# A change to a kernel

A Trainium2 kernel in raw Bass for eight cores. Each change is traced through the code before it is run; then its result is given, and at the end why.

## The inputs

From the reference program:

~~~python
kernel_name = 'mk_hybrid_d1_jaxref_1024_4c5985'
~~~

The reference program's inputs, by name, type and shape, before any split over the cores:

~~~text
L0_attn_a_x: float32 [8, 2048, 1024]
L0_attn_a_w_in: float32 [3072, 1024]
L0_attn_a_b_in: float32 [3072]
L0_attn_a_w_out: float32 [1024, 1024]
L0_attn_a_b_out: float32 [1024]
L0_attn_b_ln_g: float32 [1024]
L0_attn_b_ln_b: float32 [1024]
L0_attn_b_Wq: float32 [1024, 1024]
L0_attn_b_Wkv: float32 [1024, 128]
L0_attn_b_null_kv: float32 [2, 64]
L0_attn_b_null_attn_bias: float32 [16]
L0_attn_b_pb_w0: float32 [1, 1024]
L0_attn_b_pb_b0: float32 [1024]
L0_attn_b_pb_ln0_g: float32 [1024]
L0_attn_b_pb_ln0_b: float32 [1024]
L0_attn_b_pb_w1: float32 [1024, 1024]
L0_attn_b_pb_b1: float32 [1024]
L0_attn_b_pb_ln1_g: float32 [1024]
L0_attn_b_pb_ln1_b: float32 [1024]
L0_attn_b_pb_w2: float32 [1024, 16]
L0_attn_b_pb_b2: float32 [16]
L0_attn_b_Wo: float32 [1024, 1024]
L0_attn_b_out_ln_g: float32 [1024]
L0_attn_b_out_ln_b: float32 [1024]
L0_ffn_gate_W: float32 [1024, 8]
L0_ffn_W1: float32 [8, 1024, 512]
L0_ffn_b1: float32 [8, 512]
L0_ffn_W2: float32 [8, 512, 1024]
L0_ffn_b2: float32 [8, 1024]
L0_ffn_Ws1: float32 [1024, 512]
L0_ffn_bs1: float32 [512]
L0_ffn_Ws2: float32 [512, 1024]
L0_ffn_bs2: float32 [1024]
L0_ffn_route_scale: float32 []
~~~

## The kernel

This version passes the check below. Parts that the changes do not touch are left out, as marked.

~~~python
import contextlib
import numpy as np
import concourse.bass as bass
import concourse.mybir as mybir
from concourse.bass_utils import run_bass_kernel_spmd
F32 = mybir.dt.float32
BF16 = mybir.dt.bfloat16
AF = mybir.ActivationFunctionType
Alu = mybir.AluOpType
AX = mybir.AxisListType.X
NCORES = 8
L = 2048
D = 1024
NLT = 16
NHEAD = 16
DH = 64
CSTAB = 8.0
TW = 2176
def ts(i, n=128):
    return slice(i * n, (i + 1) * n)
def build_nc():
    nc = bass.Bass("TRN2", target_bir_lowering=False)
    def din(name, shape, dtype=F32):
        return nc.dram_tensor(name, shape, dtype, kind="ExternalInput").ap()
    X = din("x", [L, D])
    WinT = din("w_inT_t", [24, 128, 8, 128])
    BinT = din("b_inT", [128, 24])
    WoutT = din("w_outT_t", [8, 128, 1024])
    BoutR = din("b_out_row", [1, D])
# ... lines 30 to 56 left out
    PbL0B = din("pb_ln0_bT", [128, 8])
    PbB1 = din("pb_b1T", [128, 8])
    PbL1G = din("pb_ln1_gT", [128, 8])
    PbL1B = din("pb_ln1_bT", [128, 8])
# ... lines 61 to 67 stand in the diff
        return nc.dram_tensor(name, shape, dtype, kind="Internal")
    WinT_b = dscr("winT_b", [24, 128, 8, 128]).ap()
    WoutT_b = dscr("woutT_b", [8, 128, 1024]).ap()
    W1_b = dscr("w1_b", [8, 128, 4, 8, 128]).ap()
    W2_b = dscr("w2_b", [8, 128, 4, 1024]).ap()
    Ws1_b = dscr("ws1_b", [128, 4, 8, 128]).ap()
    Ws2_b = dscr("ws2_b", [128, 4, 1024]).ap()
    TBLh = dscr("tbl", [NHEAD, TW])
    TBL = TBLh.ap()
# ... lines 77 to 91 stand in the diff
        "ln_aggr", "ln_copy", "ln_log", "ln_norm", "ln_rstd", "ln_stats",
        "ln_trans", "p_center", "p_coef", "p_iota", "p_l0", "p_l1",
        "p_l1_ev", "p_l2", "p_mask", "p_mbc", "p_mcopy", "p_mlog", "p_mrow",
        "p_mrstd", "p_norm", "p_rlog", "p_rows", "p_rrstd", "p_rvar",
# ... lines 96 to 105 stand in the diff
        return stack.enter_context(nc.sbuf_tensor(name, shape, dtype))
    stream = sbuf("stream", [128, NLT, 1024], F32)
    xnT = sbuf("xnT", [128, 8, 2048], BF16)
    arA = sbuf("arA", [128, 24576], BF16)
    arB = sbuf("arB", [128, 8192], BF16)
    arC = sbuf("arC", [128, 10240], BF16)
    arD = sbuf("arD", [128, 6144], BF16)
    xn_tok = sbuf("xn_tok", [128, 2, 1024], BF16)
    ident = sbuf("identb", [128, 128], BF16)
    ident32f = sbuf("ident32f", [128, 128], F32)
    ones1 = sbuf("ones1", [1, 128], BF16)
    ones1f = sbuf("ones1f", [1, 128], F32)
    onesc = sbuf("onesc", [128, 1], BF16)
    cm8 = sbuf("cm8", [128, 1], F32)
# ... lines 120 to 123 left out
    binT = sbuf("binT_s", [128, 24], F32)
# ... lines 125 to 127 left out
    rsb = sbuf("rsb", [1, 1], F32)
    rs_b = sbuf("rs_b", [128, 1], F32)
    lngT = sbuf("lngT_s", [128, 8], F32)
    lnbTb = sbuf("lnbT_s", [128, 8], BF16)
    tb16 = sbuf("tb16", [16, 4], F32)
    nb2 = sbuf("nb2", [2, 8], F32)
    bvrow = sbuf("bvrow", [1, 64], F32)
    bvb = sbuf("bvb", [128, 64], F32)
    pbw2 = sbuf("pbw2_s", [128, 8, 16], BF16)
# ... lines 137 to 144 stand in the diff
    psA_h = stack.enter_context(nc.psum_tensor("psA", [128, 2048], F32))
    psB_h = stack.enter_context(nc.psum_tensor("psB", [128, 2048], F32))
    psA = psA_h.ap()
    psB = psB_h.ap()
    psB_bf = psB_h.ap().bitcast(BF16)
    def cb(ar, off, shape):
        v = ar.ap()[:, off:off + int(np.prod(shape))]
        if len(shape) > 1:
            names = " ".join(f"d{i}" for i in range(len(shape)))
            v = v.rearrange(f"p ({names}) -> p {names}",
                            **{f"d{i}": s for i, s in enumerate(shape)})
        return v
    def cf(ar, off, shape):
        v = ar.ap().bitcast(F32)[:, off // 2:off // 2 + int(np.prod(shape))]
        if len(shape) > 1:
            names = " ".join(f"d{i}" for i in range(len(shape)))
            v = v.rearrange(f"p ({names}) -> p {names}",
                            **{f"d{i}": s for i, s in enumerate(shape)})
        return v
# ... lines 164 to 168 left out
    h0fp = [cb(arB, 0, [8, 512]), cb(arB, 4096, [8, 512])]
    prodr = cf(arB, 0, [1024])[0:1, :]
    mtile = cb(arC, 0, [512])
    rtile = cb(arC, 512, [512])
    rowc = cf(arC, 1024, [3, 512])
    w0row = cb(arC, 5120, [1024])[0:1, :]
    b0row = cb(arC, 7168, [1024])[0:1, :]
    prs0 = cb(arD, 3072, [512])[0:1, :]
    prs1 = cb(arD, 3584, [512])[0:1, :]
# ... lines 178 to 190 stand in the diff
    ywork = cf(arD, 0, [1024])
    optT = xnT
    wq = cb(arB, 0, [8, 1024])
    wores = cb(arB, 0, [8, 1024])
    wkk = cb(arC, 0, [8, 128])
    wv = cb(arC, 1024, [8, 64])
    outg_b = cb(arC, 0, [1024])
    outb_b = cb(arC, 1024, [1024])
    kT = cb(arC, 2048, [2048])
    vA = cb(arC, 4096, [16, 128])
    ering = cb(arC, 6144, [3, 2, 512])
    vtmp = cb(arC, 9216, [4, 64])
    nkz = cb(arC, 9472, [128])
    vnul = cb(arC, 9600, [2, 128])
    flip = cb(arC, 9856, [128])
    pring = cb(arD, 0, [4, 2, 512])
    lnden = cf(arD, 4096, [1024])[64:128, :]
    recip = cf(arD, 4096, [1024])[0:64, :]
# ... lines 209 to 216 stand in the diff
        off = buf * 4096 + m * 1024 + k * 128
        return arC.ap()[:, off:off + 128]
    def w2sl(buf, hc, dc):
        off = buf * 4096 + hc * 1024 + dc * 512
        return arB.ap()[:, off:off + 512]
    rowA = rowc[0:1, 0, :]
# ... lines 223 to 228 stand in the diff
    SLOT0, TILE0 = [0], [0]
    for g_ in range(NGEN):
        SLOT0.append(SLOT0[-1] + ntiles(g_) + 1)
        TILE0.append(TILE0[-1] + ntiles(g_))
# ... lines 233 to 264 left out
    def ln_stats(v, st, lt):
        pa, g = lt % 2, st * 16 + lt
        v.bn_stats(bnst[:, 2 * pa, :], stream[:, lt, 0:512])
        v.bn_stats(bnst[:, 2 * pa + 1, :],
                   stream[:, lt, 512:1024]).then_inc(sm["ln_stats"], 1)
# ... lines 270 to 273 left out
    def ln_rstd(a, st, lt):
# ... lines 275 to 278 left out
        a.activation(lnscr[:, 4 * pa + 2:4 * pa + 3],
                     lnscr[:, 4 * pa + 1:4 * pa + 2], AF.Ln,
                     bias=eps2b[:] if st == 2 else epsb[:],
                     scale=1.00001 if st == 2 else 1.0
                     ).then_inc(sm["ln_log"], 1)
        a.wait_ge(sm["ln_log"], g + 1)
        a.activation(lnscr[:, 4 * pa + 3:4 * pa + 4],
                     lnscr[:, 4 * pa + 2:4 * pa + 3], AF.Exp,
                     scale=-0.5).then_inc(sm["ln_rstd"], 1)
# ... lines 288 to 295 left out
    def ln_transpose(t, st, lt):
        base = 2048 + (lt % 2) * 1024
# ... lines 298 to 302 left out
    def ln_copy(v, st, lt):
        base = 2048 + (lt % 2) * 1024
        v.wait_ge(sm["ln_trans"], st * 16 + lt + 1)
        v.tensor_copy(xnT[:, :, lt * 128:(lt + 1) * 128],
                      psB_bf[:, base:base + 1024].rearrange(
                          "p (a c) -> p a c", a=8)
                      ).then_inc(sm["ln_copy"], 1)
    def ln_vector(v, st, lts):
        ln_stats(v, st, lts[0])
        for i, lt in enumerate(lts):
# ... lines 313 to 318 left out
    def sync_prog(e):
        for dst, src in [(binT[:], BinT), (b1T[:], B1T), (bs1T[:], Bs1T),
# ... lines 321 to 325 left out
            e.dma_start(dst, src).then_inc(sm["d_const"], 16)
        for lt in range(NLT):
            e.dma_start(stream[:, lt, :], X[ts(lt), :]).then_inc(sm["d_x"], 16)
# ... lines 329 to 341 left out
        for lc in range(4):
            e.wait_ge(sm["f_res"], 32 + lc * 8 + 8)
            for lt4 in range(4):
                lt = lc * 4 + lt4
                e.dma_start(OUT[ts(lt), :], stream[:, lt, :]
                            ).then_inc(sm["d_out"], 16)
        e.wait_ge(sm["d_out"], NLT * 16)
    def gpsimd_prog(e):
        e.iota(posr, [[1, 2048]], base=0, channel_multiplier=0,
               allow_small_or_imprecise_dtypes=True).then_inc(sm["p_iota"], 1)
        for dst, src in [(w0row[:], PbW0), (b0row[:], B0R), (pbw2[:], PbW2t),
# ... lines 353 to 355 left out
            e.dma_start(dst, src).then_inc(sm["d_cast"], 16)
# ... lines 357 to 363 left out
        e.dma_start(NBh.ap(), tb16[:, 3:4]).then_inc(sm["d_nb"], 16)
        e.wait_ge(sm["d_nb"], 16)
        e.dma_start(nb2[:], bass.AP(NBh, 0, [[1, 2], [2, 8]]),
                    allow_slow_non_contiguous=True).then_inc(sm["d_nb"], 16)
        gpsimd_attn_a(e)
        gpsimd_ffn(e, 0)
# ... lines 370 to 406 stand in the diff
        e.dma_start(b2e, B2E).then_inc(sm["d_fconst"], 16)
        e.dma_start(g_extT[8:9, :], OnesR).then_inc(sm["d_fconst"], 16)
        for lc in range(4):
            for e_i in range(9):
                buf, gi = e_i % 2, f * 36 + lc * 9 + e_i
                if gi == 0:
                    e.wait_ge(sm["d_ffn_cast"], 64)
# ... lines 414 to 418 left out
                e.dma_start(arC.ap()[:, buf * 4096:buf * 4096 + 2048],
                            src[:, 0:2].rearrange("p a b c -> p (a b c)")
                            ).then_inc(sm["d_w1a"][buf], 16)
                e.dma_start(arC.ap()[:, buf * 4096 + 2048:(buf + 1) * 4096],
                            src[:, 2:4].rearrange("p a b c -> p (a b c)")
                            ).then_inc(sm["d_w1b"][buf], 16)
            for e_i in range(9):
                buf, gi = e_i % 2, f * 36 + lc * 9 + e_i
# ... lines 427 to 431 left out
                e.dma_start(arB.ap()[:, buf * 4096:buf * 4096 + 2048],
                            src[:, 0:2].rearrange("p a c -> p (a c)")
                            ).then_inc(sm["d_w2a"][buf], 16)
                e.dma_start(arB.ap()[:, buf * 4096 + 2048:(buf + 1) * 4096],
                            src[:, 2:4].rearrange("p a c -> p (a c)")
                            ).then_inc(sm["d_w2b"][buf], 16)
    def gpsimd_attn_b(e):
# ... lines 439 to 448 left out
        e.dma_start(outg_b, OutLnG.broadcast_to([128, D])
                    ).then_inc(sm["d_outln"], 16)
        e.dma_start(outb_b, OutLnB.broadcast_to([128, D])
                    ).then_inc(sm["d_outln"], 16)
        e.wait_ge(sm["d_outln"], 32)
        for lt in range(NLT):
# ... lines 455 to 517 left out
    def tensor_pos_stats(e, rc):
        h0 = h0fp[rc % 2]
        if rc > 0:
            e.wait_ge(sm["p_mcopy"], rc)
            e.wait_ge(sm["p_tbl"], rc)
        for fc in range(8):
            e.wait_ge(sm["p_l1_ev"], rc * 8 + fc + 1)
            e.matmul(psA[0:1, 1024:1536], onesc[:], h0[:, fc, :],
                     start=(fc == 0), stop=(fc == 7))
            e.wait_ge(sm["p_sq"], rc * 8 + fc + 1)
            e.matmul(psA[0:1, 1536:2048], onesc[:], p0sq[fc % 2],
# ... lines 529 to 614 stand in the diff
        e.wait_ge(sm["ln_copy"], FFN_LN[f] * 16 + 16)
        e.wait_ge(sm["d_fconst"], (f + 1) * 48)
        for lt in range(NLT):
# ... lines 618 to 620 left out
            for k in range(8):
                i = e.matmul(psB[:, 0:8], xnT[:, k, ts(lt)], gatesb[:, k, :],
# ... lines 623 to 627 left out
        for lc in range(4):
            for e_i in range(9):
                buf, gi = e_i % 2, f * 36 + lc * 9 + e_i
# ... lines 631 to 634 left out
                if lc > 0 and e_i == 0:
                    e.wait_ge(sm["f_res"], f * 32 + lc * 8)
# ... lines 637 to 642 left out
                for m in range(4):
                    e.wait_ge(sm["d_w1a" if m < 2 else "d_w1b"][buf],
# ... lines 645 to 652 left out
            for e_i in range(9):
                buf, gi = e_i % 2, f * 36 + lc * 9 + e_i
                nload = (f * 20 + lc * 5 + e_i // 2 + 1 if buf == 0
                         else f * 16 + lc * 4 + e_i // 2 + 1)
                if e_i == 0:
                    e.wait_ge(sm["f_gelu"], (f * 36 + lc * 9 + 9) * 4)
                    e.wait_ge(sm["f_hscaled"], (f * 32 + lc * 8 + 8) * 4)
                for hc in range(4):
                    e.wait_ge(sm["d_w2a" if hc < 2 else "d_w2b"][buf],
                              nload * 16)
                    for b in range(8):
                        ps = psA if b < 4 else psB
# ... lines 665 to 669 left out
            for b in range(8):
                ps = psA if b < 4 else psB
# ... lines 672 to 675 left out
    def tensor_bproj(e, c, i):
        n = c * 9 + i
        if n >= 4:
            c0, i0 = (n - 4) // 9, (n - 4) % 9
            if i0 == 0:
                e.wait_ge(sm["b_kev"], c0 + 1)
            else:
                e.wait_ge(sm["b_qev"], c0 * 8 + i0)
        for k in range(8):
            w = wkk[:, k, :] if i == 0 else wq[:, k, ts(i - 1)]
            mm = e.matmul(psA[:, ts(n % 4, 512)], w, xnT[:, k, ts(c, 512)],
                          start=(k == 0), stop=(k == 7))
        mm.then_inc(sm["b_proj"], 1)
    def tensor_bvalues(e, c):
        if c >= 1:
            e.wait_ge(sm["b_vev"], c)
        for j in range(4):
            for k in range(8):
                mm = e.matmul(psB[:, ts(j, 64)], xnT[:, k, ts(4 * c + j)],
                              wv[:, k, :], start=(k == 0), stop=(k == 7))
        mm.then_inc(sm["b_vmm"], 1)
# ... lines 697 to 702 left out
    def tensor_attn_b(e):
# ... lines 704 to 711 left out
        for k in range(8):
            mm = e.matmul(psB[0:1, 64:128], lnbTb[:, k:k + 1], wv[:, k, :],
                          start=(k == 0), stop=(k == 7))
        mm.then_inc(sm["b_bias_mm"], 1)
# ... lines 716 to 718 left out
        for lt in range(4):
# ... lines 720 to 722 left out
        for c in range(4):
            e.wait_ge(sm["ln_copy"], 32 + 4 * c + 4)
# ... lines 725 to 737 left out
        def scores(g, n, t):
# ... lines 739 to 741 left out
            if t is None:
                mm = e.matmul(sbank(n)[:, 0, :], nkz, qT[:, p, ts(c, 512)],
                              start=True, stop=True)
            else:
                a = lead(g, t)
                for h in range(2):
                    mm = e.matmul(sbank(n)[:, h, a:512],
# ... lines 749 to 752 left out
            mm.then_inc(sm["b_qk"], 1)
        def values(g, n, t, r):
# ... lines 755 to 761 left out
            for h in range(2):
                if t is None:
                    mm = e.matmul(obank(g)[:, h, :], vnul[:, h, :],
                                  pnull[:, g % 2, :], start=False, stop=False)
                else:
                    a = lead(g, t)
                    mm = e.matmul(obank(g)[:, h, a:512], vA[:, t, :],
                                  pring[:, r % 4, h, a:512],
                                  start=first, stop=last)
            mm.then_inc(sm["b_av"], 1)
# ... lines 772 to 781 left out
        for sub in range(8):
            pset = psA if sub % 2 == 0 else psB
            for i in range(8):
                for b in range(4):
                    if i == 0 and sub >= 2 and b % 2 == 0:
                        e.wait_ge(sm["b_res"], ((sub - 2) * 2 + b // 2) * 2 + 2)
                    mm = e.matmul(pset[:, ts(b, 512)],
# ... lines 789 to 791 left out
            mm.then_inc(sm["b_oproj"], 1)
    def scalar_prog(e):
# ... lines 794 to 796 left out
        for rc in range(4):
# ... lines 798 to 809 left out
            e.activation(mrow[0:1, 1024:1536], mrow[0:1, 512:1024], AF.Ln,
                         bias=epsb[0:1, :], scale=1.0
                         ).then_inc(sm["p_mlog"], 1)
            e.wait_ge(sm["p_mlog"], rc + 1)
            e.activation(mrow[0:1, 512:1024], mrow[0:1, 1024:1536], AF.Exp,
                         scale=-0.5).then_inc(sm["p_mrstd"], 1)
            for fc in range(8):
                e.wait_ge(sm["p_norm"], rc * 8 + fc + 1)
                e.activation(xh1[:, rc % 2, fc, :], h0[:, fc, :], AF.Silu,
                             bias=pbc[:, 5, fc:fc + 1],
                             scale=pbc[:, 4, fc:fc + 1]
                             ).then_inc(sm["p_silu1"], 1)
            e.wait_ge(sm["p_l2"], rc + 1)
            e.activation(tbl32[:, ts(rc, 512)], psA[0:16, 1024:1536],
                         AF.Identity, bias=pbb2c[0:16, :], scale=1.0
                         ).then_inc(sm["p_tbl"], 1)
# ... lines 826 to 828 left out
        e.activation(tblsb[:, 127:2175], tbl32, AF.Exp, bias=tb16[:, 1:2],
                     scale=1.0).then_inc(sm["p_texp"], 1)
# ... lines 831 to 836 left out
        e.activation(rowB, rowA, AF.Ln, bias=epsb[0:1, :], scale=1.0
                     ).then_inc(sm["p_rlog"], 1)
        e.wait_ge(sm["p_rlog"], rc + 1)
        e.activation(rowA, rowB, AF.Exp, scale=-0.5
                     ).then_inc(sm["p_rrstd"], 1)
    def scalar_pos_silu0(e, rc):
        psX = psA if rc % 2 == 0 else psB
        for fc in range(8):
# ... lines 845 to 847 left out
            e.activation(xh1[:, rc % 2, fc, :],
                         psX[:, (fc % 2) * 512:(fc % 2) * 512 + 512],
                         AF.Silu, bias=pbc[:, 2, fc:fc + 1],
# ... lines 851 to 870 stand in the diff
        for lt in range(NLT):
            e.wait_ge(sm["f_gate_mm"], f * 16 + lt + 1)
            e.activation(gwk[:, 0:8], psB[:, 0:8], AF.Sigmoid
                         ).then_inc(sm["f_sig"], 1)
        for lc in range(4):
            for e_i in range(9):
                gi = f * 36 + lc * 9 + e_i
                for m in range(4):
                    e.wait_ge(sm["f_w1"], gi * 4 + m + 1)
                    bias = (b1T[:, e_i * 4 + m:e_i * 4 + m + 1] if e_i < 8
# ... lines 881 to 884 left out
    def scalar_attn_b(e):
        for lt in range(4):
# ... lines 887 to 897 left out
        e.wait_ge(sm["d_nb"], 32)
# ... lines 899 to 909 left out
        for g in range(NGEN):
            p = g % 8
            for n, t, r in slots(g):
# ... lines 913 to 919 left out
                else:
# ... lines 921 to 923 left out
                    e.activation(ering[:, r % 3, :, a:512],
                                 sbank(n)[:, :, a:512], AF.Exp, bias=-CSTAB,
                                 scale=0.125).then_inc(sm["b_exp"], 1)
# ... lines 927 to 929 left out
        for lt in range(NLT):
# ... lines 931 to 936 left out
            e.activation(biased[:, 0:1024], pset[:, ts(j, 1024)], AF.Identity,
                         scale=1.0 / 1024.0, accum_out=lnscr[:, 8:9])
# ... lines 939 to 942 left out
            e.activation(lnscr[:, 10:11], lnscr[:, 9:10], AF.Ln, bias=epsb[:],
                         scale=1.0).then_inc(sm["b_vlog"], 1)
            e.wait_ge(sm["b_vlog"], lt + 1)
            e.activation(lnscr[:, 11:12], lnscr[:, 10:11], AF.Exp,
                         scale=-0.5).then_inc(sm["b_rstd"], 1)
    def vector_prog(e):
# ... lines 949 to 954 left out
        e.tensor_copy(rs_b[:], psB[:, 0:1]).then_inc(sm["c_rs"], 1)
# ... lines 956 to 975 left out
        for rc in range(4):
            vector_pos_mid(e, rc)
            if LNS[rc]:
                if rc == 0:
                    e.wait_ge(sm["d_x"], NLT * 16)
                ln_vector(e, 0, LNS[rc])
        e.wait_ge(sm["p_tbl"], 4)
# ... lines 983 to 988 left out
        e.tensor_scalar(tb16[:, 3:4], tb16[:, 2:3], tb16[:, 1:2], -CSTAB,
                        op0=Alu.add, op1=Alu.add).then_inc(sm["p_max"], 1)
# ... lines 991 to 996 left out
    def vector_pos_rows(e, rc):
# ... lines 998 to 1008 left out
        e.tensor_tensor(rowB, rowB, rowA, Alu.add).then_inc(sm["p_rvar"], 1)
        e.tensor_scalar(rowC, pos_n, p0sc[0:1, 3:4], p0sc[0:1, 4:5],
                        op0=Alu.mult, op1=Alu.add).then_inc(sm["p_rvar"], 1)
        e.wait_ge(sm["p_rvar"], rc * 6 + 4)
        e.scalar_tensor_tensor(rowA, rowC, 1.0, rowC, op0=Alu.mult,
                               op1=Alu.mult).then_inc(sm["p_rvar"], 1)
# ... lines 1015 to 1020 left out
        e.scalar_tensor_tensor(prs2, rowC, -1.0, rowA, op0=Alu.mult,
                               op1=Alu.mult).then_inc(sm["p_rows"], 1)
    def vector_pos_mid(e, rc):
# ... lines 1024 to 1037 left out
        e.tensor_scalar(msq, psA[0:1, 1536:2048], 1.0 / 1024.0, None,
                        op0=Alu.mult).then_inc(sm["p_mrow"], 1)
        e.wait_ge(sm["p_mrow"], rc * 3 + 1)
        e.tensor_tensor(tmp, mean, mean, Alu.mult).then_inc(sm["p_mrow"], 1)
# ... lines 1042 to 1045 left out
        e.tensor_copy(mtile, psA[:, 1024:1536])
        e.tensor_copy(rtile, psA[:, 1536:2048]).then_inc(sm["p_mcopy"], 1)
        e.wait_ge(sm["p_mcopy"], rc + 1)
        for fc in range(8):
            e.tensor_tensor(h0[:, fc, :], h0[:, fc, :], mtile, Alu.subtract
                            ).then_inc(sm["p_center"], 1)
            e.wait_ge(sm["p_center"], rc * 8 + fc + 1)
# ... lines 1053 to 1100 stand in the diff
            n = f * 16 + lt
            sc, top, w2nd = gwk[:, 8:16], gwk[:, 16:17], gwk[:, 17:18]
            e.wait_ge(sm["f_sig"], n + 1)
            e.tensor_scalar(sc, gwk[:, 0:8], rs_b[:, 0:1], None, op0=Alu.mult
                            ).then_inc(sm["f_gate"], 1)
            e.wait_ge(sm["f_gate"], n * 9 + 1)
            e.tensor_reduce(top, sc, axis=AX, op=Alu.max
# ... lines 1108 to 1134 left out
        for lc in range(4):
# ... lines 1136 to 1142 left out
            for b in range(8):
                ps = psA if b < 4 else psB
                o = stream[:, lc * 4 + b // 2, ts(b % 2, 512)]
                e.wait_ge(sm["f_sum"], f * 32 + lc * 8 + b + 1)
# ... lines 1147 to 1149 left out
    def vector_bkv(e, c, step):
        if step == 0:
            e.wait_ge(sm["b_proj"], c * 9 + 1)
            e.tensor_scalar(
# ... lines 1154 to 1156 left out
                bqk[:, 8:9], None, op0=Alu.add).then_inc(sm["b_kev"], 1)
# ... lines 1158 to 1160 left out
            e.tensor_tensor(vtmp,
                            psB[:, 0:256].rearrange("p (a d) -> p a d", a=4),
                            bass.AP(bvb, 0, [[64, 128], [0, 4], [1, 64]]),
                            Alu.add).then_inc(sm["b_vev"], 1)
# ... lines 1165 to 1169 left out
    def vector_attn_b(e):
# ... lines 1171 to 1173 left out
        e.tensor_copy(bvrow[:], psB[0:1, 64:128]).then_inc(sm["b_bvrow"], 1)
# ... lines 1175 to 1181 left out
        e.tensor_copy(bqk[:], psB[:, 0:9]).then_inc(sm["b_bias_ev"], 1)
        for lt in range(NLT):
# ... lines 1184 to 1228 left out
        e.wait_ge(sm["d_outln"], 32)
        for lt in range(NLT):
# ... lines 1231 to 1244 left out
            for dc in range(2):
                e.tensor_scalar(yw[:, ts(dc, 512)],
                                pset[:, ts(j * 2 + dc, 512)], lnscr[:, 8:9],
                                lnscr[:, 11:12], op0=Alu.subtract,
                                op1=Alu.mult).then_inc(sm["b_onorm"], 1)
            e.wait_ge(sm["b_onorm"], 2 * lt + 2)
            e.tensor_tensor(yw[:, 0:512], yw[:, 0:512], outg_b[:, 0:512],
                            Alu.mult).then_inc(sm["b_rlg"], 1)
            e.wait_ge(sm["b_rlg"], lt + 1)
            e.tensor_tensor(yw[:, 0:512], yw[:, 0:512], outb_b[:, 0:512],
                            Alu.add).then_inc(sm["b_rlb"], 1)
            e.wait_ge(sm["b_rlb"], lt + 1)
            e.tensor_tensor(stream[:, lt, 0:512], stream[:, lt, 0:512],
                            yw[:, 0:512], Alu.add).then_inc(sm["b_res"], 1)
            e.wait_ge(sm["b_rb"], lt + 1)
            e.tensor_tensor(stream[:, lt, 512:1024], stream[:, lt, 512:1024],
                            yw[:, 512:1024], Alu.add).then_inc(sm["b_res"], 1)
# ... lines 1262 to 1269 left out
def _host_prep(inputs):
    f = np.float32
    gi = lambda k: np.asarray(inputs[k], f)
    w_in, w_out = gi("L0_attn_a_w_in"), gi("L0_attn_a_w_out")
    b_in, b_out = gi("L0_attn_a_b_in"), gi("L0_attn_a_b_out")
    Wq, Wkv, Wo = gi("L0_attn_b_Wq"), gi("L0_attn_b_Wkv"), gi("L0_attn_b_Wo")
    gate_W = gi("L0_ffn_gate_W")
    W1, W2 = gi("L0_ffn_W1"), gi("L0_ffn_W2")
    Ws1, Ws2 = gi("L0_ffn_Ws1"), gi("L0_ffn_Ws2")
# ... lines 1279 to 1288 stand in the diff
        gate_W.reshape(8, 128, 8).transpose(1, 0, 2))
    d["W1_t"] = np.ascontiguousarray(
        W1.reshape(8, 8, 128, 4, 128).transpose(0, 2, 3, 1, 4))
    d["b1T"] = np.ascontiguousarray(
        b1.reshape(8, 4, 128).transpose(2, 0, 1).reshape(128, 32))
    d["W2_t"] = np.ascontiguousarray(
        W2.reshape(8, 4, 128, 1024).transpose(0, 2, 1, 3))
    d["b2ext"] = np.ascontiguousarray(
        np.concatenate([b2, bs2.reshape(1, D)], axis=0))
# ... lines 1298 to 1307 left out
        np.concatenate([Wk, Wk], axis=1).reshape(8, 128, 128)
# ... lines 1309 to 1328 left out
    d["pb_w2_t"] = np.ascontiguousarray(
        gi("L0_attn_b_pb_w2").reshape(8, 128, 16).transpose(1, 0, 2))
    for nm, key in [("pb_b0T", "L0_attn_b_pb_b0"),
# ... lines 1332 to 1334 left out
                    ("pb_ln1_gT", "L0_attn_b_pb_ln1_g"),
                    ("pb_ln1_bT", "L0_attn_b_pb_ln1_b")]:
        d[nm] = np.ascontiguousarray(gi(key).reshape(8, 128).T)
# ... lines 1338 to 1348 stand in the diff
    d["selE"] = np.ascontiguousarray(se.reshape(9, 1024))
    return d
def kernel(**inputs):
    shared = _host_prep(inputs)
    x = np.asarray(inputs["L0_attn_a_x"], np.float32)
# ... lines 1354 to 1361 left out
~~~

## The check

Each version is built for the chip and then run in the instruction-level simulator with its race detector on. The run must end, and the outputs must be finite and agree with the reference within bounds. A version can fail by a data race, a semaphore race, a deadlock, NaN or inf, wrong values, a read of memory that it has not written, or a refusal by the build. The simulator fills memory that was never written with NaN and refuses most reads of bytes that still belong to an earlier tile.

## Change 1, to the kernel above

~~~diff
--- before.py
+++ after.py
@@ -61,7 +61,7 @@
     PbB2 = din("pb_b2c", [16, 1])
     B0R = din("pb_b0_row", [1, D])
     Ident = din("ident", [128, 128])
-    PairSel = din("pairsel", [8, 512])
+    HeadSel = din("headsel", [32, 2048])
     SelE = din("selE", [9, 1024])
     OUT = nc.dram_tensor("out", [L, D], F32, kind="ExternalOutput").ap()
     def dscr(name, shape, dtype=BF16):
@@ -77,15 +77,15 @@
     NBh = dscr("nullb", [NHEAD, 1], F32)
     stack = contextlib.ExitStack()
     sm = {n: stack.enter_context(nc.semaphore(n)) for n in (
-        "a_oproj", "a_proj", "a_proj_ev", "a_ratio", "a_ratio_bc",
-        "a_ratio_t", "a_ratio_tp", "a_recip", "a_res", "a_vscaled",
+        "a_exp", "a_oproj", "a_pj", "a_pjm", "a_qk", "a_ratio", "a_recip",
+        "a_red", "a_res", "a_sum",
         "b_av", "b_bias_ev", "b_bias_mm", "b_bvrow", "b_exp", "b_flip",
         "b_kev", "b_lnd", "b_mul", "b_norm", "b_nullz", "b_onorm", "b_oproj",
         "b_proj", "b_qev", "b_qk", "b_rb", "b_rec", "b_res", "b_rg",
         "b_rlb", "b_rlg", "b_rstd", "b_sumsq", "b_var", "b_vev", "b_vlog",
         "b_vmm", "b_vones", "b_vrev", "b_wscaled", "c_ones", "c_rs",
         "c_rs_mm", "d_bout", "d_cast", "d_const", "d_eb0", "d_fconst",
-        "d_ffn_cast", "d_kpack", "d_nb", "d_out", "d_outln", "d_pairsel",
+        "d_ffn_cast", "d_nb", "d_out", "d_outln", "d_sel",
         "d_pbw1", "d_tbl", "d_wkv", "d_wo", "d_woa", "d_wq", "d_x",
         "f_gate", "f_gate_mm", "f_gate_tp", "f_gelu",
         "f_gext", "f_hscaled", "f_res", "f_sig", "f_sum", "f_w1", "f_w2",
@@ -96,10 +96,12 @@
         "p_max", "p_silu0", "p_silu1", "p_sq", "p_stat", "p_tbl", "p_texp",
     )}
     for n in (
-        "a_exp", "a_qk", "d_w1a", "d_w1b", "d_w2a", "d_w2b", "d_win",
+        "d_w1a", "d_w1b", "d_w2a", "d_w2b",
     ):
         sm[n] = [stack.enter_context(nc.semaphore(f"{n}{i}"))
                  for i in range(2)]
+    sm["d_win"] = [stack.enter_context(nc.semaphore(f"d_win{i}"))
+                   for i in range(6)]
     sm["d_eb"] = [stack.enter_context(nc.semaphore(f"d_eb{i}r"))
                   for i in range(4)]
     def sbuf(name, shape, dtype):
@@ -137,8 +139,8 @@
     pbc = sbuf("pbc", [128, 6, 8], F32)
     pbb2c = sbuf("pbb2c", [16, 1], F32)
     p0sc = sbuf("p0sc", [1, 8], F32)
-    Sa = sbuf("Sa", [128, 128], F32)
-    Ra = sbuf("Ra", [128, 128], F32)
+    Sa = sbuf("Sa", [128, 2, 64], F32)
+    Ra = sbuf("Ra", [128, 2, 64], F32)
     bqk = sbuf("bqk", [128, 9], F32)
     gwk = sbuf("gwk", [128, 24], F32)
     gtok = sbuf("gtok", [128, 8], BF16)
@@ -178,13 +180,16 @@
     prs2 = cb(arD, 4096, [512])[0:1, :]
     p0sq = [cb(arC, 4096, [512]), cb(arC, 6144, [512])]
     mrow = cf(arD, 0, [1536])[0:1, :]
-    xproj = cb(arA, 0, [12, 2048])
-    kpack = cb(arB, 0, [4, 2048])
-    woa = cb(arB, 0, [4, 1024])
-    RhT = cb(arB, 4096, [2048])[0:8, :]
-    wjbuf = cb(arC, 0, [2, 8, 128])
-    escr = cb(arC, 2048, [2048])
-    escr2 = cb(arC, 4096, [2048])
+    vT = cb(arA, 0, [8, 2048])
+    qkb = cb(arA, 16384, [2, 2, 2048])
+    woa = cb(arB, 0, [8, 1024])
+    wring = cb(arC, 0, [6, 8, 128])
+    esum = [cf(arC, 6144, [1024]), xn_tok.ap().rearrange(
+        "p a c -> p (a c)").bitcast(F32)]
+    escr = cb(arD, 0, [1024])
+    RhT = cb(arD, 1024, [2, 128])[0:32, :, :]
+    hsel = cb(arD, 1280, [16, 128])[0:32, :, :]
+    boutR = cb(arD, 3328, [1024])[0:1, :]
     hid = cb(arA, 0, [9, 4, 512])
     g_extT = cb(arD, 0, [2048])[0:9, :]
     qT = cb(arA, 0, [8, 2048])
@@ -209,8 +214,6 @@
     pnull = xn_tok.ap().rearrange("p a c -> p (a c)")[:, 0:1024].rearrange(
         "p (a c) -> p a c", a=2)
     biased = cf(arA, 20480, [2048])
-    boutR = cb(arB, 6144, [1024])[0:1, :]
-    pairsel = cb(arB, 7168, [512])[0:8, :]
     selE = cb(arA, 18432, [1024])[0:9, :]
     b2e = cb(arA, 19456, [1024])[0:9, :]
     def w1sl(buf, m, k):
@@ -223,6 +226,27 @@
     rowB = rowc[0:1, 1, :]
     rowC = rowc[0:1, 2, :]
     ywk = [ywork, cf(arD, 2048, [1024]), cf(arD, 4096, [1024])]
+    def a_jobs(v):
+        p, w = v // 32, v % 32
+        if p >= 1 and w == 2:
+            return [("ratio", p - 1, 0)]
+        if p >= 1 and 4 <= w < 8:
+            return [("spread", p - 1, w - 4)]
+        if p < 7 and w >= 8 and w % 2 == 0:
+            return [("proj", p + 1, (w - 8) // 2)]
+        if p == 7 and w >= 8:
+            return [("out", 7, w - 8)]
+        return []
+    A_HEAD = [("proj", 0, i) for i in range(12)]
+    A_TAIL = [("ratio", 7, 0)] + [("spread", 7, i) for i in range(4)]
+    A_JOBS = A_HEAD + [x for v in range(256) for x in a_jobs(v)] + A_TAIL
+    A_INDEX = {x: k for k, x in enumerate(A_JOBS)}
+    A_PROJ_ITEM = [A_INDEX[("proj", j // 3, (j % 3) * 4 + 3)]
+                   for j in range(24)]
+    def abank(u):
+        return (psA[:, 0:1024], psA[:, 1024:2048], psB[:, 0:1024])[u % 3]
+    def pjbank(k):
+        return psB[:, 1024 + (k % 2) * 512:1536 + (k % 2) * 512]
     NGEN = 32
     def ntiles(g):
         return 4 * (g // 8 + 1)
@@ -370,37 +394,25 @@
         gpsimd_attn_b(e)
         gpsimd_ffn(e, 1)
     def gpsimd_attn_a(e):
-        e.wait_ge(sm["ln_copy"], 16)
-        for half in range(2):
-            if half == 1:
+        e.wait_ge(sm["p_tbl"], 4)
+        e.dma_start(hsel, HeadSel.rearrange("a (b c) -> a b c", b=16)
+                    ).then_inc(sm["d_sel"], 16)
+        e.dma_start(boutR, BoutR).then_inc(sm["d_bout"], 16)
+        for j in range(24):
+            if j >= 6:
+                e.wait_ge(sm["a_pjm"], A_PROJ_ITEM[j - 6] + 1)
+            e.dma_start(wring[:, j % 6, :, :], WinT[j]
+                        ).then_inc(sm["d_win"][j % 6], 16)
+            if j == 5:
+                e.dma_start(woa, WoutT.rearrange("a p c -> p a c")
+                            ).then_inc(sm["d_woa"], 16)
+            if j == 11:
                 for d_, s_ in [(W1_b, W1t), (Ws1_b, Ws1t), (W2_b, W2t),
                                (Ws2_b, Ws2t)]:
                     e.dma_start(d_, s_).then_inc(sm["d_ffn_cast"], 16)
-            for jj in range(12):
-                j, buf = half * 12 + jj, jj % 2
-                if j >= 2:
-                    e.wait_ge(sm["a_proj"], (j - 2) * 4 + 4)
-                e.dma_start(wjbuf[:, buf, :, :], WinT[j]
-                            ).then_inc(sm["d_win"][buf], 16)
-            for pp in range(4):
-                c0 = 3 * pp
-                e.wait_ge(sm["a_proj_ev"], (half * 12 + c0) * 4 + 4)
-                e.wait_ge(sm["a_proj_ev"], (half * 12 + c0 + 2) * 4 + 4)
-                e.dma_start(kpack[0:64, pp, :], xproj[64:128, c0, :]
-                            ).then_inc(sm["d_kpack"], 16)
-                e.dma_start(kpack[64:128, pp, :], xproj[0:64, c0 + 2, :]
-                            ).then_inc(sm["d_kpack"], 16)
-            for par in range(2):
-                e.wait_ge(sm["a_exp"][par], half * 64 + 64)
-            e.dma_start(pairsel, PairSel).then_inc(sm["d_pairsel"], 16)
-            if half == 0:
-                e.dma_start(boutR, BoutR).then_inc(sm["d_bout"], 16)
-            e.dma_start(woa, WoutT[4 * half:4 * half + 4]
-                        .rearrange("a p c -> p a c")
-                        ).then_inc(sm["d_woa"], 16)
     def gpsimd_ffn(e, f):
         if f == 0:
-            e.wait_ge(sm["a_res"], 64)
+            e.wait_ge(sm["a_res"], 32)
         else:
             e.wait_ge(sm["b_res"], 32)
         e.dma_start(selE, SelE).then_inc(sm["d_fconst"], 16)
@@ -529,86 +541,79 @@
                      start=(fc == 0), stop=(fc == 7)
                      ).then_inc(sm["p_stat"], 1)
     def tensor_attn_a(e):
-        for half in range(2):
-            for jj in range(12):
-                j, buf = half * 12 + jj, jj % 2
-                e.wait_ge(sm["d_win"][buf], (half * 6 + jj // 2 + 1) * 16)
-                if jj == 0:
-                    if half == 0:
-                        e.wait_ge(sm["ln_copy"], 16)
-                        e.wait_ge(sm["p_tbl"], 4)
-                    else:
-                        e.wait_ge(sm["a_res"], 32)
-                for lsub in range(4):
-                    n = j * 4 + lsub
-                    if jj * 4 + lsub >= 2:
-                        e.wait_ge(sm["a_proj_ev"], n - 1)
-                    for k in range(8):
-                        i = e.matmul(psB[:, ts(lsub % 2, 512)],
-                                     wjbuf[:, buf, k, :],
-                                     xnT[:, k, ts(lsub, 512)],
-                                     start=(k == 0), stop=(k == 7))
-                    i.then_inc(sm["a_proj"], 1)
-            e.wait_ge(sm["d_kpack"], (half + 1) * 128)
-            e.wait_ge(sm["a_proj_ev"], (half + 1) * 48)
-            for pp in range(4):
-                for qt in range(16):
-                    g = half * 64 + pp * 16 + qt
-                    for par in range(2):
-                        c, base = 3 * pp + par, 64 * par
-                        ps = psA if par == 0 else psB
-                        if g > 0:
-                            e.wait_ge(sm["a_exp"][par], g)
-                        for mc in range(4):
-                            i = e.matmul(ps[:, ts(mc, 512)],
-                                         xproj[base:base + 64, c, ts(qt)],
-                                         kpack[base:base + 64, pp,
-                                               ts(mc, 512)],
-                                         start=True, stop=True)
-                        i.then_inc(sm["a_qk"][par], 1)
-            e.wait_ge(sm["a_ratio"], half + 1)
-            for qt in range(16):
-                if qt == 8:
-                    e.wait_ge(sm["a_ratio_t"], half * 16 + 8)
-                i = e.transpose(psA[0:8, ts(qt % 8)],
-                                bass.AP(Ra, qt, [[128, 128], [16, 8]]),
-                                ident32f[:])
-                if qt % 8 == 7:
-                    i.then_inc(sm["a_ratio_tp"], 1)
-            e.wait_ge(sm["d_pairsel"], (half + 1) * 16)
-            e.wait_ge(sm["d_bout"], 16)
-            e.wait_ge(sm["a_ratio_t"], half * 16 + 16)
-            for lc in range(4):
-                for pp in range(4):
-                    idx = lc * 4 + pp
-                    if idx >= 2:
-                        e.wait_ge(sm["a_vscaled"], half * 16 + idx - 1)
-                    e.matmul(psB[:, ts(idx % 2, 512)], pairsel[0:8, ts(pp)],
-                             RhT[0:8, ts(lc, 512)], start=True, stop=True
-                             ).then_inc(sm["a_ratio_bc"], 1)
-            e.wait_ge(sm["d_woa"], (half + 1) * 16)
-            for lt in range(NLT):
-                for dc in range(2):
-                    b = (lt % 4) * 2 + dc
-                    ps = psA if b < 4 else psB
-                    o = ps[:, ts(b % 4, 512)]
-                    if b in (4, 5):
-                        e.wait_ge(sm["a_vscaled"], half * 16 + 16)
-                    else:
-                        e.wait_ge(sm["a_vscaled"],
-                                  half * 16 + (lt // 4) * 4 + 4)
-                    if lt >= 4:
-                        e.wait_ge(sm["a_res"],
-                                  half * 32 + (lt - 4) * 2 + dc + 1)
-                    for pp in range(4):
-                        i = e.matmul(o, xproj[:, 3 * pp, ts(lt)],
-                                     woa[:, pp, ts(dc, 512)],
-                                     start=(pp == 0),
-                                     stop=(pp == 3 and half == 1))
-                    if half == 0:
-                        i = e.matmul(o, ones1[:], boutR[0:1, ts(dc, 512)],
-                                     start=False, stop=True)
-                    i.then_inc(sm["a_oproj"], 1)
+        def job(kind, p, i):
+            k = A_INDEX[(kind, p, i)]
+            ps = pjbank(k)
+            if k >= 2:
+                e.wait_ge(sm["a_pj"], k - 1)
+            if kind == "proj":
+                j, lsub = 3 * p + i // 4, i % 4
+                e.wait_ge(sm["d_win"][j % 6], (j // 6 + 1) * 16)
+                for kk in range(8):
+                    mm = e.matmul(ps, wring[:, j % 6, kk, :],
+                                  xnT[:, kk, ts(lsub, 512)],
+                                  start=(kk == 0), stop=(kk == 7))
+            elif kind == "ratio":
+                e.wait_ge(sm["a_ratio"], p + 1)
+                mm = e.transpose(ps[0:32, 0:128], Ra[:, p % 2, 0:32],
+                                 ident32f[:])
+            elif kind == "spread":
+                e.wait_ge(sm["a_pj"], A_INDEX[("ratio", p, 0)] + 1)
+                for q in range(4):
+                    mm = e.matmul(ps[:, ts(q)], hsel[:, 4 * i + q, :],
+                                  RhT[:, p % 2, :], start=True, stop=True)
+            else:
+                lt, dc = i // 2, i % 2
+                for pp in range(7):
+                    e.matmul(ps, vT[:, pp, ts(lt)], woa[:, pp, ts(dc, 512)],
+                             start=(pp == 0), stop=False)
+                mm = e.matmul(ps, ones1[:], boutR[0:1, ts(dc, 512)],
+                              start=False, stop=True)
+            mm.then_inc(sm["a_pjm"], 1)
+        e.wait_ge(sm["ln_copy"], 16)
+        e.wait_ge(sm["p_tbl"], 4)
+        for kind, p, i in A_HEAD:
+            job(kind, p, i)
+        e.wait_ge(sm["d_sel"], 16)
+        e.wait_ge(sm["d_woa"], 16)
+        e.wait_ge(sm["d_bout"], 16)
+        for v in range(256):
+            p, qt, half = v // 32, v // 2 % 16, v % 2
+            if v % 32 == 0:
+                e.wait_ge(sm["a_pj"], A_INDEX[("proj", p, 7)] + 1)
+            if v >= 1:
+                e.wait_ge(sm["a_exp"], 2 * v - 1)
+            for mc in range(2):
+                for h in range(2):
+                    hs = slice(64 * h, 64 * h + 64)
+                    mm = e.matmul(abank(2 * v + h)[:, ts(mc, 512)],
+                                  qkb[hs, p % 2, 0, ts(qt)],
+                                  qkb[hs, p % 2, 1, ts(2 * half + mc, 512)],
+                                  start=True, stop=True)
+                    if mc == 1:
+                        mm.then_inc(sm["a_qk"], 1)
+            for kind, p, i in a_jobs(v):
+                job(kind, p, i)
+        for kind, p, i in A_TAIL:
+            job(kind, p, i)
+        e.wait_ge(sm["a_exp"], 512)
+        for lt in range(NLT):
+            if lt % 4 == 0:
+                e.wait_ge(sm["a_pj"], A_INDEX[("spread", 7, lt // 4)] + 1)
+            for dc in range(2):
+                n = lt * 2 + dc
+                ps = (psA, psB)[n % 6 // 4][:, ts(n % 6 % 4, 512)]
+                if n >= 6:
+                    e.wait_ge(sm["a_res"], n - 5)
+                for pp in range(0 if lt >= 12 else 7, 8):
+                    mm = e.matmul(ps, vT[:, pp, ts(lt)],
+                                  woa[:, pp, ts(dc, 512)],
+                                  start=(pp == 0 or lt < 12),
+                                  stop=(pp == 7 and lt < 12))
+                if lt >= 12:
+                    mm = e.matmul(ps, ones1[:], boutR[0:1, ts(dc, 512)],
+                                  start=False, stop=True)
+                mm.then_inc(sm["a_oproj"], 1)
     def tensor_ffn(e, f):
         for lt in range(NLT):
             ln_transpose(e, FFN_LN[f], lt)
@@ -851,20 +856,22 @@
                          scale=pbc[:, 1, fc:fc + 1]
                          ).then_inc(sm["p_silu0"], 1)
     def scalar_attn_a(e):
-        for half in range(2):
-            for pp in range(4):
-                for qt in range(16):
-                    g = half * 64 + pp * 16 + qt
-                    for par in range(2):
-                        col = (2 * pp + par) * 16 + qt
-                        ps = psA if par == 0 else psB
-                        e.wait_ge(sm["a_qk"][par], g + 1)
-                        if g == 64 and par == 0:
-                            e.wait_ge(sm["a_ratio"], 1)
-                        e.activation(escr if par == 0 else escr2, ps[:, :],
-                                     AF.Exp, bias=cm8[:], scale=0.125,
-                                     accum_out=Sa[:, col:col + 1]
-                                     ).then_inc(sm["a_exp"][par], 1)
+        for u in range(512):
+            v, h = u // 2, u % 2
+            p, qt, half = v // 32, v // 2 % 16, v % 2
+            col = half * 32 + h * 16 + qt
+            e.wait_ge(sm["a_qk"], u + 1)
+            if u % 64 == 0 and p >= 2:
+                e.wait_ge(sm["a_ratio"], p - 1)
+            if h == 0:
+                e.activation(escr, abank(u), AF.Exp, bias=-CSTAB, scale=0.125,
+                             accum_out=Sa[:, p % 2, col:col + 1]
+                             ).then_inc(sm["a_exp"], 1)
+            else:
+                if v >= 2:
+                    e.wait_ge(sm["a_red"], v - 1)
+                e.activation(esum[v % 2], abank(u), AF.Exp, bias=-CSTAB,
+                             scale=0.125).then_inc(sm["a_exp"], 1)
     def scalar_ffn(e, f):
         for lt in range(NLT):
             ln_rstd(e, FFN_LN[f], lt)
@@ -1053,48 +1060,59 @@
             e.tensor_tensor(h0[:, fc, :], h0[:, fc, :], rtile, Alu.mult
                             ).then_inc(sm["p_norm"], 1)
     def vector_attn_a(e):
+        def job(kind, p, i):
+            k = A_INDEX[(kind, p, i)]
+            ps = pjbank(k)
+            e.wait_ge(sm["a_pjm"], k + 1)
+            if kind == "proj":
+                j, lsub = 3 * p + i // 4, i % 4
+                if j % 3 < 2 and p >= 2:
+                    e.wait_ge(sm["a_qk"], (p - 1) * 64)
+                dst = (vT[:, p, ts(lsub, 512)] if j % 3 == 2
+                       else qkb[:, p % 2, j % 3, ts(lsub, 512)])
+                o = e.tensor_scalar(dst, ps, binT[:, j:j + 1], None,
+                                    op0=Alu.add)
+            elif kind == "ratio":
+                o = e.tensor_copy(RhT[:, p % 2, :], ps[0:32, 0:128])
+            elif kind == "spread":
+                dst = vT[:, p, ts(i, 512)]
+                o = e.tensor_tensor(dst, dst, ps, Alu.mult)
+            else:
+                dst = stream[:, i // 2, ts(i % 2, 512)]
+                o = e.scalar_tensor_tensor(dst, ps, 1.0, dst, op0=Alu.mult,
+                                           op1=Alu.add)
+            o.then_inc(sm["a_pj"], 1)
         e.wait_ge(sm["d_tbl"], 16)
-        for half in range(2):
-            for jj in range(12):
-                j = half * 12 + jj
-                for lsub in range(4):
-                    e.wait_ge(sm["a_proj"], j * 4 + lsub + 1)
-                    e.tensor_scalar(xproj[:, jj, ts(lsub, 512)],
-                                    psB[:, ts(lsub % 2, 512)],
-                                    binT[:, j:j + 1], None, op0=Alu.add
-                                    ).then_inc(sm["a_proj_ev"], 1)
-            for par in range(2):
-                e.wait_ge(sm["a_exp"][par], half * 64 + 64)
-            if half == 1:
-                e.wait_ge(sm["a_ratio_tp"], 2)
-            e.reciprocal(Ra[:], Sa[:]).then_inc(sm["a_recip"], 1)
-            e.wait_ge(sm["a_recip"], half + 1)
-            e.tensor_tensor(Ra[:], Sa[:], Ra[:], Alu.mult
-                            ).then_inc(sm["a_ratio"], 1)
-            for qt in range(16):
-                e.wait_ge(sm["a_ratio_tp"], half * 2 + qt // 8 + 1)
-                e.tensor_copy(RhT[0:8, ts(qt)], psA[0:8, ts(qt % 8)]
-                              ).then_inc(sm["a_ratio_t"], 1)
-            for lc in range(4):
-                for pp in range(4):
-                    c0, idx = 3 * pp, lc * 4 + pp
-                    e.wait_ge(sm["a_ratio_bc"], half * 16 + idx + 1)
-                    e.tensor_tensor(xproj[0:64, c0, ts(lc, 512)],
-                                    xproj[0:64, c0 + 1, ts(lc, 512)],
-                                    psB[0:64, ts(idx % 2, 512)], Alu.mult)
-                    e.tensor_tensor(xproj[64:128, c0, ts(lc, 512)],
-                                    xproj[64:128, c0 + 2, ts(lc, 512)],
-                                    psB[64:128, ts(idx % 2, 512)], Alu.mult
-                                    ).then_inc(sm["a_vscaled"], 1)
-            for lt in range(NLT):
-                for dc in range(2):
-                    b = (lt % 4) * 2 + dc
-                    ps = psA if b < 4 else psB
-                    e.wait_ge(sm["a_oproj"], half * 32 + lt * 2 + dc + 1)
-                    e.scalar_tensor_tensor(
-                        stream[:, lt, ts(dc, 512)], ps[:, ts(b % 4, 512)],
-                        1.0, stream[:, lt, ts(dc, 512)], op0=Alu.mult,
-                        op1=Alu.add).then_inc(sm["a_res"], 1)
+        for kind, p, i in A_HEAD:
+            job(kind, p, i)
+        for v in range(256):
+            p, qt, half = v // 32, v // 2 % 16, v % 2
+            for kind, jp, i in a_jobs(v):
+                job(kind, jp, i)
+            col = half * 32 + 16 + qt
+            e.wait_ge(sm["a_exp"], 2 * v + 2)
+            e.tensor_reduce(Sa[:, p % 2, col:col + 1], esum[v % 2],
+                            axis=AX, op=Alu.add).then_inc(sm["a_red"], 1)
+            if v % 32 == 31:
+                sa, ra = Sa[:, p % 2, :], Ra[:, p % 2, :]
+                e.wait_ge(sm["a_red"], v + 1)
+                e.tensor_tensor(sa[:, 0:32], sa[:, 0:32], sa[:, 32:64],
+                                Alu.add).then_inc(sm["a_sum"], 1)
+                e.wait_ge(sm["a_sum"], p + 1)
+                e.reciprocal(ra[:, 32:64], sa[:, 0:32]
+                             ).then_inc(sm["a_recip"], 1)
+                e.wait_ge(sm["a_recip"], p + 1)
+                e.tensor_tensor(ra[:, 0:32], sa[:, 0:32], ra[:, 32:64],
+                                Alu.mult).then_inc(sm["a_ratio"], 1)
+        for kind, p, i in A_TAIL:
+            job(kind, p, i)
+        for n in range(32):
+            ps = (psA, psB)[n % 6 // 4][:, ts(n % 6 % 4, 512)]
+            dst = stream[:, n // 2, ts(n % 2, 512)]
+            e.wait_ge(sm["a_oproj"], n + 1)
+            e.scalar_tensor_tensor(dst, ps, 1.0, dst, op0=Alu.mult,
+                                   op1=Alu.add).then_inc(sm["a_res"], 1)
+        e.wait_ge(sm["a_res"], 32)
     def vector_ffn(e, f):
         ln_vector(e, FFN_LN[f], list(range(NLT)))
         for lt in range(NLT):
@@ -1279,10 +1297,12 @@
     b1, b2 = gi("L0_ffn_b1"), gi("L0_ffn_b2")
     bs1, bs2 = gi("L0_ffn_bs1"), gi("L0_ffn_bs2")
     d = {}
-    w_inT = np.ascontiguousarray(w_in.T)
+    perm = np.array([(2 * p + h) * 192 + 64 * j + i for p in range(8)
+                     for j in range(3) for h in range(2) for i in range(64)])
+    w_inT = np.ascontiguousarray(w_in[perm].T)
     d["w_inT_t"] = np.ascontiguousarray(
         w_inT.reshape(8, 128, 24, 128).transpose(2, 1, 0, 3))
-    d["b_inT"] = np.ascontiguousarray(b_in.reshape(24, 128).T)
+    d["b_inT"] = np.ascontiguousarray(b_in[perm].reshape(24, 128).T)
     d["w_outT_t"] = np.ascontiguousarray(w_out.T.reshape(8, 128, 1024))
     d["b_out_row"] = b_out.reshape(1, D)
     d["gate_W_t"] = np.ascontiguousarray(
@@ -1338,11 +1358,11 @@
     d["pb_b2c"] = gi("L0_attn_b_pb_b2").reshape(16, 1)
     d["pb_b0_row"] = gi("L0_attn_b_pb_b0").reshape(1, D)
     d["ident"] = np.eye(128, dtype=f)
-    ps = np.zeros((8, 4, 128), f)
-    for pp in range(4):
-        ps[2 * pp, pp, 0:64] = 1.0
-        ps[2 * pp + 1, pp, 64:128] = 1.0
-    d["pairsel"] = np.ascontiguousarray(ps.reshape(8, 512))
+    hs = np.zeros((2, 16, 16, 128), f)
+    for qt in range(16):
+        hs[0, qt, qt, 0:64] = 1.0
+        hs[1, qt, qt, 64:128] = 1.0
+    d["headsel"] = np.ascontiguousarray(hs.reshape(32, 2048))
     se = np.zeros((9, 8, 128), f)
     for e_i in range(8):
         se[e_i, e_i, :] = 1.0
~~~

### Trace

1. Hunks in order.
- Inputs: `pairsel` becomes `headsel` [32,2048].
- Semaphores: `a_pj`, `a_pjm`, `a_red`, `a_sum`, `d_sel` arrive; `a_exp` and `a_qk` become single; `d_win` has 6.
- Sa and Ra become [128,2,64].
- Views: vT and qkb in arA, woa in arB, wring and esum[0] in arC, esum[1] over xn_tok, escr/RhT/hsel/boutR in arD.
- Job lists and the bank helpers `abank`, `pjbank`.
- gpsimd: loads and the `a_res` target 32.
- Tensor, scalar and vector attention A: rewritten.
- Host: `perm` on w_in and b_in, `headsel`.

2. Extents in bf16 elements. arA: vT 0..16384, qkb 16384..24576, the full size. arB: woa 8*1024 = 8192, full. arC: wring 6*1024 = 6144, then esum[0] 6144..8192. arD: escr 0..1024, RhT 1024..1280, hsel 1280..3328, boutR 3328..4352, below 6144. xn_tok holds 2048 bf16, which is 1024 fp32. Nothing overlaps. Semaphores: 10 names replaced by 10, `d_kpack` and `d_pairsel` by `d_sel`, and 14 pair members by 8+6; one fewer overall.

3. Do early DMAs hit bytes of the position stage? gpsimd waits `p_tbl` 4, and that increment follows `p_l2` of rc=3, hence the readers of mrow, h0, prs and the row buffers. hsel, wring and woa land over those dead bytes. Where tbl32 and tblsb live is in left-out lines (164 to 168). Vector keeps `e.wait_ge(sm["d_tbl"], 16)` before writing arA. The printed views in arB and arC belong to stages that finish before `p_tbl` 4. No printed conflict remains.

4. Job order. A_HEAD is items 0..11. For p=0, w=8,10,...,30 gives proj(1,0..11). For p=1, w=2 is ratio 0, w=4..7 is spread 0, and w=8.. is proj 2. For p=7, w=8..31 gives out 0..23, so lt 0..11. A_TAIL is ratio 7 and four spreads. Tensor and vector walk the same list, so `a_pjm` and `a_pj` count in list order. Bank k%2: tensor waits `a_pj` >= k-1, meaning item k-2 is evacuated, the previous user of that bank. Item 0 writes psB 1024..1536, where LN transposes were; `ln_copy` 16 closes it.

5. Weight ring. Slot j%6 is reloaded after `a_pjm` passes the last matmul of j-6; j=6 waits item 3+1. Only one load per slot is in flight, and target `(j // 6 + 1) * 16` is exact. j=11 waits proj(1,11), at v=30; its casts total 64 as before. Tensor's `d_woa` wait after A_HEAD depends on a load issued at j=5 without any ring wait. No cycle there.

6. Score banks. Do u=2v and 2v+1 overwrite unread data? Three slots: the previous users are u-3 = 2v-3 and 2v-2. The wait `a_exp` >= 2v-1 covers u up to 2v-2. v=1: banks 2 and 0, wait 1, u=0 read. v=255: wait 509, u=508 read. The `a_qk` increment for h=0 comes on its mc=1 matmul, and the Trainium skill's TensorE page says matmuls complete in program order, so `u + 1` is sound. The two heads use row tiles 0 and 64 but write different banks, which the PSUM page requires. pjbank holds psB's upper two banks, disjoint from abank.

7. qkb reuse: proj p evacuates into p%2 after `a_qk` >= (p-1)*64; p=2 waits 64, all scores of pair 0. Scores of pair p wait item (proj,p,7), covering q and k. Both hold.

8. Exponentials. esum[v%2] is rewritten after `a_red` >= v-1, the reduce of v-2. Vector reads after `a_exp` 2v+2. For escr, successive writers chain through `a_qk` and `a_exp`, and nobody reads it. xn_tok as esum[1]: transposes of the first LN ended before `ln_copy` 16, which tensor passed before any score; the next LN follows vector's `a_red` 256 wait. The bias `-CSTAB` form also appears for ering, an immediate.

9. Sums. Columns: half*32 + h*16 + qt, filled by accum for h=0 and reduce for h=1; each of the 64 is written before the add at v%32==31, with `a_exp` 64(p+1) and `a_red` v+1 waited. Then `a_sum` and `a_recip` order the same-engine chain. Scalar overwrites Sa[p%2] only after `a_ratio` >= p-1; p=2 needs 1, pair 0's ratio. Vector's own writes there come behind scalar's. Ra[p%2] is rewritten after vector waited `a_pjm` for ratio p-2.

10. Ratio and spread. The transpose takes [128,32] fp32 into [32,128] fp32 PSUM; RhT row h*16+qt. hsel row h*16+qt holds ones in block qt, rows 64h..64h+63. Spread i writes four 128-column blocks 4i+q in one bank; each has start=True, which clears bits only, and nothing accumulates. vT columns ts(i,512) match. RhT visibility: tensor waits `a_pj` past the ratio item. Correct values.

11. Host permutation: tile 3p+j, row 64h+i maps to head (2p+h), part j, element i. The removed code read q at xproj[0:64,3pp], k at rows 64..128, v at tile 3pp+1 rows 0..63; the odd head's q, k, v follow at offsets 192, 256, 320. Both agree, and woa chunk p holds rows 128p..128p+127, the same head pair.

12. Output. out 0 is the item after spread(6,3); its wait covers spread(6,2), and it reads only columns 0..128 from spread(6,0). lt=8..11 needs spread(6,2), done earlier. For lt<12 the last pass adds pp=7 with start and stop both true; lt>=12 runs pp=0..7 plus bias. Each row gets eight chunks and one bias. Final banks n%6: n=6 waits `a_res` 1, n=31 waits 26, the user n-6. `a_exp` 512 frees all score banks first. The second addition to stream for lt<12 follows the first through `a_pj`, tensor and `a_oproj`.

13. Deadlock? At v, vector's job needs tensor's job at v, which needs scores v and item k-2, handled at an earlier v. Scores v need exp 2v-2; exp of odd u needs only reduce v-2. At v=32p+2 tensor waits `a_ratio` p, which vector gives after exps 64p, whose scores are already issued. Every dependency points backwards, so it drains.

14. Next stage: `a_res` totals 32, matching gpsimd_ffn. Its loads over selE/b2e (qkb), arB (woa), arC (wring, esum) and g_extT follow vector's last residual, after tensor's last reads and `a_exp` 512. Left-out lines may name old buffers, but none printed do.

15. Weighing: no fault was reached. The riskiest new access is the three-slot score ring, closed by `e.wait_ge(sm["a_exp"], 2 * v - 1)`; next is esum over xn_tok, closed by `ln_copy` 16 before, `a_red` v-1 between its writes and `a_red` 256 after. Remaining doubt is the unseen table placement and the bitcast of a rearranged view. The forecast is a pass.

Verdict before the run: it passes the check (chance of passing: 85 in 100).

### Result

The version passed the check. It also gave the right result on a Trainium2 chip.

## Why change 1 passed

A near version produced NaN or inf:

~~~text
NonfiniteError: arC has 31 nan elements, 0.189208984375%
~~~

From that version to this one:

~~~diff
--- before.py
+++ after.py
@@ -185,5 +185,6 @@
     woa = cb(arB, 0, [8, 1024])
     wring = cb(arC, 0, [6, 8, 128])
-    esum = cf(arC, 6144, [2, 1024])
+    esum = [cf(arC, 6144, [1024]), xn_tok.ap().rearrange(
+        "p a c -> p (a c)").bitcast(F32)]
     escr = cb(arD, 0, [1024])
     RhT = cb(arD, 1024, [2, 128])[0:32, :, :]
@@ -870,5 +871,5 @@
                 if v >= 2:
                     e.wait_ge(sm["a_red"], v - 1)
-                e.activation(esum[:, v % 2, :], abank(u), AF.Exp, bias=-CSTAB,
+                e.activation(esum[v % 2], abank(u), AF.Exp, bias=-CSTAB,
                              scale=0.125).then_inc(sm["a_exp"], 1)
     def scalar_ffn(e, f):
@@ -1091,5 +1092,5 @@
             col = half * 32 + 16 + qt
             e.wait_ge(sm["a_exp"], 2 * v + 2)
-            e.tensor_reduce(Sa[:, p % 2, col:col + 1], esum[:, v % 2, :],
+            e.tensor_reduce(Sa[:, p % 2, col:col + 1], esum[v % 2],
                             axis=AX, op=Alu.add).then_inc(sm["a_red"], 1)
             if v % 32 == 31:
~~~

The near version broke in the scratch for the odd heads' exponentials. This version splits it: `cf(arC, 6144, [1024])` covers arC elements 6144 to 8192, and the second slot lies over `xn_tok`. The near version's `cf(arC, 6144, [2, 1024])` ran on to 10240, the end of arC.

No printed view of the earlier stages, nor `w1sl`, goes above 8192 in arC. Attention B's `vtmp`, `nkz`, `vnul`, `flip` and the last slot of `ering` lie there. Elements 6144 to 8192 are rewritten by the FFN weight loads before attention B; elements from 8192 on are not.

The message fits this. 31 NaNs at 0.189208984375% means 16384 elements, a 128 by 128 block. Low halves of the fp32 exponentials read as BF16 are NaN in about 254 of 65536 patterns. With half of the elements low halves, about 32 are expected, so the block was probably all residue. `nkz` and `flip` have that size, as does one half of `vnul`; the block read is likely one of these, but which one cannot be told, since their writes are left out. Memory never written holds NaN, and this version passes without touching those bytes in attention A, so the block must have been written before the near version's second slot overwrote it.

In this version `xn_tok` is free: its transposes ended before `ln_copy` 16, and vector's reduces come before the next LN. The rule comes from the code's offsets and the message.

The trace in hindsight. The forecast was right. One sentence of step 3 is false as written: not all printed views in arB and arC belong to stages that finish before `p_tbl` 4, since attention B's `wq`, `vtmp`, `nkz`, `vnul` and `flip` lie there too. The slip did not change the verdict, but it passed over the very views that the near version damaged. The decision rested on steps 6 and 8; their counts recompute: v=1 waits 1, v=255 waits 509, and the last reduce brings `a_red` to 256. Step 8 closed the `xn_tok` lifetime. Step 2 placed the first slot at 6144 to 8192 but compared it only with attention A's own views; why the scratch must stay below `nkz`, `vnul` and `flip`, which attention B reads, was never asked, so the real risk was only half closed. Step 3 and step 14 rested on left-out lines for the table's place and for old buffer names. The pass settles both doubts of step 15: the table's placement does no harm, and the bitcast of the rearranged view builds.

To carry over. When new scratch is laid over a shared arena, check its end offset against views of later stages as well as those of its own stage, and ask which bytes are rewritten before those stages read them.
